# A change to a kernel

A Trainium2 kernel in Tile. Each change is traced through the code before it is run; then its result is given, and at the end why.

## The inputs

From the reference program:

~~~python
kernel_name = 'mk_seq_preln_d2_jaxref_r8_d6b3ec'
~~~

The reference program's inputs, by name, type and shape:

~~~text
L0_attn_x: float32 [2, 1024, 128]
L0_attn_Wq: float32 [16, 64, 128]
L0_attn_bq: float32 [16, 64]
L0_attn_Wk: float32 [16, 64, 128]
L0_attn_bk: float32 [16, 64]
L0_attn_Wv: float32 [16, 64, 128]
L0_attn_bv: float32 [16, 64]
L0_attn_proj: float32 [1024, 128]
L0_ffn_W: float32 [128, 128]
L0_ffn_Wp: float32 [32, 128]
L0_ffn_bp: float32 [32]
L0_ffn_sim: float32 [32, 4]
L0_ffn_temp: float32 [1]
L0_ffn_Wd0: float32 [1, 128]
L0_ffn_Wu0: float32 [128, 1]
L0_ffn_Wd1: float32 [2, 128]
L0_ffn_Wu1: float32 [128, 2]
L0_ffn_Wd2: float32 [4, 128]
L0_ffn_Wu2: float32 [128, 4]
L0_ffn_Wd3: float32 [8, 128]
L0_ffn_Wu3: float32 [128, 8]
L1_attn_W_k: float32 [128, 128]
L1_attn_W_v: float32 [128, 128]
L1_attn_W_o: float32 [128, 128]
L1_ffn_Wr1: float32 [128, 32]
L1_ffn_br1: float32 [32]
L1_ffn_Wr2: float32 [32, 8]
L1_ffn_br2: float32 [8]
L1_ffn_Ws1: float32 [128, 512]
L1_ffn_bs1: float32 [512]
L1_ffn_Ws2: float32 [512, 128]
L1_ffn_bs2: float32 [128]
L1_ffn_We1: float32 [8, 128, 512]
L1_ffn_be1: float32 [8, 512]
L1_ffn_We2: float32 [8, 512, 128]
L1_ffn_be2: float32 [8, 128]
~~~

## The kernel

This version passes the check below. Parts that the changes do not touch are left out, as marked.

~~~python
import math
from contextlib import ExitStack, contextmanager
import concourse.bass as bass
import concourse.tile as tile
from concourse import mybir
from concourse.masks import make_identity
from concourse._compat import with_exitstack
FP = mybir.dt.float32
AF = mybir.ActivationFunctionType
ALU = mybir.AluOpType
AX = mybir.AxisListType
P = 128
EPS = 1e-5
NEG = -1e30
@with_exitstack
def two_layers(ctx: ExitStack, tc: tile.TileContext, a: dict, out: bass.AP):
    nc = tc.nc
    V, S, G, T = nc.vector, nc.scalar, nc.gpsimd, nc.tensor
    B, SEQ, D = a["L0_attn_x"].shape
    H, DH, _ = a["L0_attn_Wq"].shape
    NC = H * DH // P
    NB = SEQ // P
    NT = B * NB
    TOK = B * SEQ
    NG = TOK // 512
    ranks = [a[f"L0_ffn_Wd{i}"].shape[0] for i in range(4)]
    roff = [sum(ranks[:i]) for i in range(4)]
    NR = sum(ranks)
    NP = a["L0_ffn_Wp"].shape[0]
    H1, DK = 16, 8
    NE, _, I = a["L1_ffn_We1"].shape
    NF = I // P
    NH = a["L1_ffn_Wr1"].shape[1]
    const = ctx.enter_context(tc.tile_pool(name="const", bufs=1))
    xnp = ctx.enter_context(tc.tile_pool(name="xnp", bufs=2))
    work = ctx.enter_context(tc.tile_pool(name="work", bufs=3))
    small = ctx.enter_context(tc.tile_pool(name="small", bufs=4))
    banks = {}
    @contextmanager
    def dealt(**tags):
        assert sum(n * size for n, size in tags.values()) == 8
        with tc.tile_pool(name="ps", bufs=1, space=bass.MemoryType.PSUM) as pool:
            banks.update(pool=pool, tags=tags)
            yield
    def bank(tag):
        n, size = banks["tags"][tag]
        return banks["pool"].tile([P, size, 512], FP, tag=tag, name=f"{tag}p", bufs=n)
    def big():
        return bank("big")
    def tr():
        return bank("tr").rearrange("p o (j q) -> p (o j) q", q=P)
    def acc():
        return bank("acc").rearrange("p o (j q) -> p (o j) q", q=P)
    def mm(o, lhsT, rhs, start=True, stop=True):
        T.matmul(o, lhsT=lhsT, rhs=rhs, start=start, stop=stop)
    def bcast(ap, axis, shape):
        return ap.unsqueeze(axis).to_broadcast(list(shape))
    x = const.tile([P, NT, D], FP, name="x")
# ... lines 59 to 62 left out
    ident = const.tile([P, P], FP, name="ident")
    make_identity(nc, ident)
    def rsqrt_parts(y, v, least, op):
        c = small.tile(list(v.shape), FP, tag="rsq", name="rsq")
        def bound():
            V.tensor_scalar(c, v, least, None, op)
        def guess():
            S.activation(y, c, AF.Ln)
            S.activation(y, y, AF.Exp, scale=-0.5)
        def refine():
            V.tensor_tensor(c, c, y, ALU.mult)
            V.tensor_tensor(c, c, y, ALU.mult)
            V.tensor_scalar(c, c, -0.5, 1.5, ALU.mult, ALU.add)
            V.tensor_tensor(y, y, c, ALU.mult)
        return bound, guess, refine
    def rsqrt(*of):
        for part in rsqrt_parts(*of):
            part()
    def layernorm_T():
        xnT = xnp.tile([P, TOK], FP, tag="xnT", name="xnT")
        for g in range(NG):
            mv = small.tile([P, 4, 2], FP, tag="mv", name="mv")
            for j in range(4):
                st = small.tile([P, V.BN_STATS_DIM], FP, tag="st", name="st")
                V.bn_stats(st, x[:, 4 * g + j, :])
                V.bn_aggr(mv[:, j, :], st)
            rstd = small.tile([P, 4], FP, tag="rstd", name="rstd")
            rsqrt(rstd, mv[:, :, 1], EPS, ALU.add)
            t = tr()
            for j in range(4):
                xn = work.tile([P, D], FP, tag="xn", name="xn")
                V.tensor_scalar(
                    xn, x[:, 4 * g + j, :], mv[:, j, 0:1], rstd[:, j : j + 1],
                    ALU.subtract, ALU.mult,
                )
                T.transpose(t[:, j, :], xn, ident)
            V.tensor_copy(xnT[:, bass.ts(g, 512)], t.rearrange("p j q -> p (j q)"))
        return xnT
    def transposed(dst, src):
        n, m = src.shape
        t = tr()
        T.transpose(t[:m, 0, :n], src, ident[:n, :n])
        V.tensor_copy(dst, t[:m, 0, :n])
    wkT = const.tile([P, D], FP, name="wkT")
    m2 = const.tile([P, D], FP, name="m2")
    iota = const.tile([P, 1, NE], FP, name="iota")
    for e in range(NE):
        G.memset(iota[:, :, e : e + 1], float(NE - e))
    wr1 = const.tile([P, NH], FP, name="wr1")
    br1 = const.tile([NH, 1], FP, name="br1")
    wr2 = const.tile([NH, NE], FP, name="wr2")
    br2 = const.tile([P, 1, NE], FP, name="br2")
    be1 = const.tile([P, (NE + 1) * NF], FP, name="be1")
    be2 = const.tile([NE + 1, D], FP, name="be2")
    left = const.tile([P, NT, H1, 32], FP, name="left")
    with ExitStack() as l0:
        wp = l0.enter_context(tc.tile_pool(name="l0w", bufs=1))
        wqkvT = wp.tile([P, 3, H * DH], FP, name="wqkvT")
        RH = SEQ // H
        M2 = H // 2
        assert 2 * DH == P and 2 * RH == P and NC == NB and NB == 8
        proj = wp.tile([P, M2, D], FP, name="proj")
        bvb = wp.tile([P, H * DH], FP, name="bvb")
        bqk = wp.tile([P, 2 * NC], FP, name="bqk")
        mask = wp.tile([P, SEQ], FP, name="mask")
        W = NR + 4 + NP
        wall = wp.tile([P, D + W], FP, name="wall")
        brow = wp.tile([P, 1, W], FP, name="brow")
        wu = wp.tile([P, 2, D], FP, name="wu")
        G.memset(wu, 0.0)
        G.memset(mask, 0.0)
        for r in range(2):
            half = mask[r * DH : (r + 1) * DH, SEQ - P :]
            G.affine_select(
                out=half, in_=half, compare_op=ALU.is_ge, fill=-NEG, base=r,
                pattern=[[-1, P]], channel_multiplier=2,
            )
        qkv = l0.enter_context(tc.tile_pool(name="qkv", bufs=2))
        zp = l0.enter_context(tc.tile_pool(name="zp", bufs=2))
        side = l0.enter_context(tc.tile_pool(name="side", bufs=1))
        early = l0.enter_context(ExitStack())
        early.enter_context(dealt(big=(2, 2), tr=(2, 1), acc=(2, 1)))
        stage = early.enter_context(tc.tile_pool(name="stage", bufs=1))
        nat = []
        for i, k in enumerate("qkv"):
            w = stage.tile([P, NC, D], FP, name=f"nat_{k}")
# ... lines 149 to 151 left out
            )
            nat.append(w)
        bnat = stage.tile([2 * NC, P], FP, name="bnat")
        for i, k in enumerate("qk"):
            nc.gpsimd.dma_start(
                bnat[i * NC : (i + 1) * NC, :],
                a[f"L0_attn_b{k}"].rearrange("(c two) d -> c (two d)", two=2),
            )
        nc.gpsimd.dma_start(bvb, a["L0_attn_bv"].rearrange("h d -> (h d)").partition_broadcast(P))
# ... lines 161 to 166 left out
        for k, src in names.items():
            raw[k] = stage.tile(list(src.shape), FP, name=f"raw_{k}")
            nc.gpsimd.dma_start(raw[k], src)
        raw["wd"] = stage.tile([NR, D], FP, name="raw_wd")
        raw["wu"] = stage.tile([P, P], FP, name="raw_wu")
# ... lines 172 to 179 left out
        simI = stage.tile([NP, 4 + NP], FP, name="simI")
        nc.gpsimd.dma_start(simI[:, :4], a["L0_ffn_sim"])
        bp = stage.tile([NP, 1], FP, name="bp")
        nc.gpsimd.dma_start(bp, a["L0_ffn_bp"].unsqueeze(1))
        temp = stage.tile([P, 1], FP, name="temp")
# ... lines 185 to 189 left out
        raw["be1"] = stage.tile([(NE + 1) * NF, P], FP, name="raw_be1")
        nc.gpsimd.dma_start(raw["be1"][: NE * NF, :], a["L1_ffn_be1"].rearrange("e (f p) -> (e f) p", p=P))
        nc.gpsimd.dma_start(raw["be1"][NE * NF :, :], a["L1_ffn_bs1"].rearrange("(f p) -> f p", p=P))
        nc.gpsimd.dma_start(be2[:NE, :], a["L1_ffn_be2"])
        nc.gpsimd.dma_start(be2[NE:, :], a["L1_ffn_bs2"].unsqueeze(0))
        G.memset(left[:, :, :, DK:].rearrange("p n h k -> p (n h) k"), 0.0)
        G.memset(left.rearrange("p n h k -> p (n h) k")[:, :, DK : DK + 1], 1.0)
        xnT = layernorm_T()
        xn2T = xnp.tile([P, TOK], FP, tag="xnT", name="xn2T")
        for i in range(3):
            for c0 in range(0, NC, 4):
                t = tr()
                for c in range(4):
                    T.transpose(t[:, c, :], nat[i][:, c0 + c, :], ident)
                V.tensor_copy(wqkvT[:, i, c0 * P : (c0 + 4) * P], t.rearrange("p j q -> p (j q)"))
        transposed(bqk, bnat)
        def small_weights():
            sc, dn, pr = D + NR, D, D + NR + 4
            for dst, k in (
                (wall[:, :D], "w"), (wall[:, dn : dn + NR], "wd"), (wall[:, pr : pr + NP], "wp"),
                (wkT, "wk"), (be1, "be1"),
            ):
                transposed(dst, raw[k])
            t = tr()
            T.transpose(t[:, 0, :], raw["wu"], ident)
            for j in range(2):
                V.tensor_copy(wu[j * DH : (j + 1) * DH, j, :], t[j * DH : (j + 1) * DH, 0, :])
            sim = simI[:, :4]
            sq = stage.tile([NP, 4], FP, name="simsq")
            V.tensor_tensor(sq, sim, sim, ALU.mult)
            ones = stage.tile([NP, P], FP, name="ones")
            V.memset(ones, 1.0)
            t = tr()
            mm(t[:, 0, :4], ones, sq)
            colscale = stage.tile([P, 4], FP, name="colscale")
            rsqrt(colscale, t[:, 0, :4], 1e-24, ALU.max)
            V.tensor_scalar(temp, temp, float(math.log(1.0 / 0.01)), None, ALU.min)
            S.activation(temp, temp, AF.Exp)
            V.tensor_scalar(colscale, colscale, temp, None, ALU.mult)
            t = tr()
            mm(t[:, 0, :4], raw["wp"], sim)
            V.tensor_tensor(wall[:, sc : sc + 4], t[:, 0, :4], colscale, ALU.mult)
            V.tensor_copy(simI[:, 4:], ident[:NP, :NP])
            V.tensor_scalar(ones, ones, bp, None, ALU.mult)
            t = tr()
            mm(t[:, 0, : 4 + NP], ones, simI)
            V.memset(brow, 0.0)
            V.tensor_copy(brow[:, 0, NR:], t[:, 0, : 4 + NP])
            V.tensor_tensor(brow[:, 0, NR : NR + 4], brow[:, 0, NR : NR + 4], colscale, ALU.mult)
            wvT = stage.tile([P, D], FP, name="wvT")
            woT = stage.tile([P, D], FP, name="woT")
            transposed(wvT, raw["wv"])
            transposed(woT, raw["wo"])
            bd = stage.tile([P, D], FP, name="bd")
            t = tr()
            mm(t[:, 0, :], wvT, wkT)
            V.tensor_scalar(bd, t[:, 0, :], 1.0 / math.sqrt(DK), None, ALU.mult)
            bd3 = bd.rearrange("p (h k) -> p h k", k=DK)
            G.affine_select(
                out=bd3, in_=bd3, compare_op=ALU.is_ge, fill=0.0, base=0,
                pattern=[[-DK, H1], [0, DK]], channel_multiplier=1,
            )
            G.affine_select(
                out=bd3, in_=bd3, compare_op=ALU.is_ge, fill=0.0, base=DK - 1,
                pattern=[[DK, H1], [0, DK]], channel_multiplier=-1,
            )
            t = tr()
            mm(t[:, 0, :], bd, woT)
            V.tensor_copy(m2, t[:, 0, :])
        SC = 1.0 / math.sqrt(DH)
        def project(unit):
            b, c = divmod(unit["n"], NC)
            q = unit["q"] = qkv.tile([P, NB, 2, DH], FP, tag="q", name="q")
            k = unit["k"] = qkv.tile([P, SEQ], FP, tag="k", name="k")
            v = unit["v"] = qkv.tile([P, NB, P], FP, tag="v", name="v", bufs=3)
            cols = bass.ts(c, P)
            def heads(which, xs):
                t = acc().rearrange("p j q -> p (j q)")
                for hh in range(2):
                    hs = slice(hh * DH, (hh + 1) * DH)
                    mm(t[hs, :], wqkvT[:, which, c * P + hh * DH : c * P + (hh + 1) * DH], xs)
                return t
            def do_q(j, xs):
                t = heads(0, xs)
                S.activation(
                    q[:, 4 * j : 4 * j + 4].rearrange("p i r u -> p i u r"),
                    t.rearrange("p (i u r) -> p i u r", r=2, u=DH),
                    AF.Identity, bias=bqk[:, c : c + 1], scale=-SC,
                )
            def do_k(j, xs):
                t = heads(1, xs)
                S.activation(k[:, bass.ts(j, 512)], t, AF.Identity, bias=bqk[:, NC + c : NC + c + 1])
            def do_v(j, xs):
                t = acc()
                for i in range(4):
                    for half in range(2):
                        hs = slice(half * DH, (half + 1) * DH)
                        mm(t[hs, i, :], xs[:, i * P + half * DH : i * P + (half + 1) * DH], wqkvT[:, 2, cols])
                V.tensor_tensor(
                    v[:, 4 * j : 4 * j + 4, :], t, bcast(bvb[:, cols], 1, [P, 4, P]), ALU.add
                )
            out = []
            for f in (do_q, do_k, do_v):
                for j in range(SEQ // 512):
                    xs = xnT[:, b * SEQ + j * 512 : b * SEQ + (j + 1) * 512]
                    out.append(lambda f=f, j=j, xs=xs: f(j, xs))
            return out
        def scores(it):
            i, unit = it["i"], it["unit"]
            n = (i + 1) * P
            it["sc"] = [bank("sc").rearrange("p c q -> p (c q)")[:, :n] for hh in range(2)]
            for o in range(0, n, 512):
                w = min(512, n - o)
                for hh in range(2):
                    hs = slice(hh * DH, (hh + 1) * DH)
                    mm(
                        it["sc"][hh][:, o : o + w],
                        unit["q"][hs, i].rearrange("p r u -> p (r u)"), unit["k"][hs, o : o + w],
                    )
        def weigh(it):
            n = (it["i"] + 1) * P
            it["sum"] = small.tile([P, 2], FP, tag="sums", name="sums")
            it["p"] = []
            for hh in range(2):
                nmax = small.tile([P, 1], FP, tag="nmax", name="nmax")
                p = pp.tile([P, SEQ], FP, tag=f"p{hh}", name=f"p{hh}")
                V.tensor_tensor_reduce(
                    out=p[:, :n], in0=it["sc"][hh], in1=mask[:, SEQ - n :],
                    scale=1.0, scalar=-NEG, op0=ALU.add, op1=ALU.min, accum_out=nmax,
                )
                S.activation(
                    p[:, :n], p[:, :n], AF.Exp, bias=nmax, scale=-1.0,
                    accum_out=it["sum"][:, hh : hh + 1],
                )
                it["p"].append(p)
        def divide(it):
            n = (it["i"] + 1) * P
            r = small.tile([P, 2], FP, tag="rz", name="rz")
            V.reciprocal(r, it["sum"])
            for hh in range(2):
                p = it["p"][hh]
                G.tensor_scalar(p[:, :n], p[:, :n], r[:, hh : hh + 1], SC, ALU.mult, ALU.mult)
        def flip(it, hh):
            i, g = it["i"], it["i"] // 4
            group = it["group"]
            if i % 4 == 0:
                group["pT", hh] = tp.tile([P, 4 * g + 4, 4, 2, DH], FP, tag=f"pT{g}{hh}", name=f"pT{g}{hh}")
            t = bank("flip").rearrange("p r (j u) -> p r j u", u=DH)
            for j in range(i + 1):
                for r in range(2):
                    rs = slice(r * DH, (r + 1) * DH)
                    T.transpose(t[:, r, j, :], it["p"][hh][rs, bass.ts(j, P)], ident[rs, rs])
            it["t", hh] = t[:, :, : i + 1, :]
        def keep(it, hh):
            i = it["i"]
            copy = (V.tensor_copy, S.copy)[hh]
            copy(
                it["group"]["pT", hh][:, : i + 1, i % 4].rearrange("p j r u -> p r j u"), it["t", hh]
            )
        def attend(group):
            g, unit = group["g"], group["unit"]
            v = unit["v"]
            def head(hh, j0, j1):
                if hh == 0 and j0 == 0:
                    group["z"] = bank("z")[:, 0, :]
                for j in range(j0, j1):
                    i0 = max(0, j - 4 * g)
                    for r in range(2):
                        mm(
                            group["z"][r * DH : (r + 1) * DH, hh * 256 + i0 * DH : (hh + 1) * 256],
                            v[:, j, hh * DH : (hh + 1) * DH],
                            group["pT", hh][:, j, i0:, r, :],
                            start=j == 0, stop=j == 4 * g + 3,
                        )
            def leave():
                zT = unit["zT"]
                V.tensor_copy(
                    zT[:, :, :, 32 * g : 32 * g + 32].rearrange("p m h q -> p h q m"),
                    group["z"].rearrange("p (h q m) -> p h q m", h=2, m=M2),
                )
            half = 2 * g + 2
            return [
                lambda: head(0, 0, half), lambda: head(0, half, 2 * half),
                lambda: head(1, 0, half), lambda: (head(1, half, 2 * half), leave()),
            ]
        def finish(unit):
            o2 = acc()
            n, zT = unit["n"], unit["zT"]
            for m in range(M2):
                for hh in range(2):
                    mm(
                        o2[hh * DH : (hh + 1) * DH, 0, :], zT[:, m, hh, :], proj[:, m, :],
                        start=m == 0, stop=m == M2 - 1,
                    )
            V.tensor_tensor(x[:, n, :], o2[:, 0, :], x[:, n, :], ALU.add)
        def normed(pair):
            n0 = pair["n0"]
            def start():
                mv = pair["mv"] = small.tile([P, 2, 2], FP, tag="mv2", name="mv2")
                for j in range(2):
                    st = small.tile([P, V.BN_STATS_DIM], FP, tag="st", name="st")
                    V.bn_stats(st, x[:, n0 + j, :])
                    V.bn_aggr(mv[:, j, :], st)
                pair["rstd"] = small.tile([P, 2], FP, tag="rstd2", name="rstd2")
                pair["parts"] = rsqrt_parts(pair["rstd"], mv[:, :, 1], EPS, ALU.add)
                pair["parts"][0]()
            def end():
                pair["parts"][2]()
                xn = pair["xn"] = side.tile([P, 2, D], FP, tag="xn2", name="xn2")
                for j in range(2):
                    G.tensor_scalar(
                        xn[:, j, :], x[:, n0 + j, :], pair["mv"][:, j, 0:1], pair["rstd"][:, j : j + 1],
                        ALU.subtract, ALU.mult,
                    )
            return [(no, start), (lambda: pair["parts"][1](), end), (no, no)]
        no = lambda: None
        def turned(xs, dst):
            t = acc()
            for j in range(xs.shape[1]):
                for half in range(2):
                    hs = slice(half * DH, (half + 1) * DH)
                    mm(t[hs, j, :], xs[:, j, hs], ident)
            S.copy(dst, t[:, : xs.shape[1], :].rearrange("p j q -> p (j q)"))
        def tokens(lhsT, rhs, n, tag):
            t = acc().rearrange("p j q -> p (j q)").rearrange("p (t q) -> p t q", t=2)
            for j in range(2):
                for half in range(2):
                    hs = slice(half * DH, (half + 1) * DH)
                    mm(t[hs, j, :n], lhsT(j)[:, hs], rhs(j))
            o = side.tile([P, 2, n], FP, tag=tag, name=tag)
            S.copy(o, t[:, :, :n])
            return o
        s2 = [P, 2, 4]
        def feed_forward(n0):
            pair = {"n0": n0}
            x2 = x[:, n0 : n0 + 2, :]
            def turn():
                xT = pair["xT"] = side.tile([P, 2 * P], FP, tag="xT", name="xT")
                turned(pair["xn"], xT)
            def project():
                pair["o"] = tokens(lambda j: pair["xT"][:, bass.ts(j, P)], lambda j: wall, D + W, "o")
            def split():
                o = pair["o"]
                G.tensor_tensor(x2, x2, o[:, :, :D], ALU.add)
                r = pair["r"] = side.tile([P, 2, W], FP, tag="r", name="r")
                G.tensor_tensor(r, o[:, :, D:], brow.to_broadcast([P, 2, W]), ALU.add)
                p2 = pair["p2"] = side.tile([P, 2, NP], FP, tag="p2", name="p2")
                G.tensor_tensor(p2, r[:, :, NR + 4 :], r[:, :, NR + 4 :], ALU.mult)
            def rank():
                red = pair["red"] = small.tile([P, 2], FP, tag="red2", name="red2")
                V.tensor_reduce(red, pair["p2"], AX.X, ALU.add)
                pair["norm"] = small.tile([P, 2], FP, tag="norm2", name="norm2")
                pair["parts"] = rsqrt_parts(pair["norm"], red, 1e-24, ALU.max)
                pair["parts"][0]()
            def guess():
                pair["parts"][1]()
            def order():
                pair["parts"][2]()
                lg = pair["lg"] = small.tile(s2, FP, tag="lg2", name="lg2")
                V.tensor_tensor(lg, pair["r"][:, :, NR : NR + 4], bcast(pair["norm"], 2, s2), ALU.mult)
                top = small.tile([P, 2], FP, tag="top2", name="top2")
                hot = pair["hot"] = small.tile(s2, FP, tag="hot2", name="hot2")
                V.tensor_reduce(top, lg, AX.X, ALU.max)
                V.tensor_tensor(hot, lg, bcast(top, 2, s2), ALU.is_equal)
                V.tensor_tensor(lg, lg, bcast(top, 2, s2), ALU.subtract)
            def soften():
                S.activation(pair["lg"], pair["lg"], AF.Exp)
            def choose():
                red, hot, lg, r = pair["red"], pair["hot"], pair["lg"], pair["r"]
                V.tensor_tensor(hot, hot, iota[:, :, :4].to_broadcast(s2), ALU.mult)
                V.tensor_reduce(red, hot, AX.X, ALU.max)
                V.tensor_tensor(hot, hot, bcast(red, 2, s2), ALU.is_equal)
                V.tensor_tensor(hot, hot, lg, ALU.mult)
                V.tensor_reduce(red, lg, AX.X, ALU.add)
                V.reciprocal(red, red)
                V.tensor_tensor(hot, hot, bcast(red, 2, s2), ALU.mult)
            def weight():
                hot, r = pair["hot"], pair["r"]
                d = pair["d"] = downs[(n0 // 2) % 2]
                for e in range(4):
                    part = slice(roff[e], roff[e] + ranks[e])
                    V.tensor_tensor(
                        d.rearrange("p (t k) -> p t k", t=2)[:, :, part], r[:, :, part],
                        hot[:, :, e : e + 1].to_broadcast([P, 2, ranks[e]]), ALU.mult,
                    )
            def turn_down():
                dT = pair["dT"] = side.tile([P, P], FP, tag="dT", name="dT")
                turned(pair["d"].unsqueeze(1), dT)
            def up():
                pair["u"] = tokens(lambda j: pair["dT"], lambda j: wu[:, j, :], D, "u")
            def add():
                G.tensor_tensor(x2, x2, pair["u"], ALU.add)
            def turn_again():
                turned(pair["xn"], xn2T[:, n0 * P : (n0 + 2) * P])
            return [
                *normed(pair), (turn, no), (project, split), (no, rank), (guess, order), (soften, choose),
                (no, weight), (turn_down, no), (up, add), *normed(pair), (turn_again, no),
            ]
        downs = [side.tile([P, P], FP, name=f"down{i}") for i in range(2)]
        for d in downs:
            G.memset(d, 0.0)
        units = [{"n": n} for n in range(B * NC)]
        items = []
        for unit in units:
            for g in range(2):
                group = {"g": g, "unit": unit}
                items += [{"unit": unit, "group": group, "i": 4 * g + i} for i in range(4)]
        V.tensor_scalar(bqk[:, :NC], bqk[:, :NC], -SC, None, ALU.mult)
        small_weights()
        early.close()
        pp = l0.enter_context(tc.tile_pool(name="pp", bufs=3))
        tp = l0.enter_context(tc.tile_pool(name="tp", bufs=1))
        l0.enter_context(dealt(sc=(2, 2), flip=(1, 2), z=(1, 1), acc=(1, 1)))
        for piece in project(units[0]):
            piece()
        todo, later, ends, sides = [], [], [], []
        LAG = 2
        order = {
            mybir.EngineType.PE, mybir.EngineType.DVE, mybir.EngineType.Activation, mybir.EngineType.Pool
        }
        l0.enter_context(tc.manual_schedule(engines=order))
        n = 0
        while n < len(items) + LAG or todo or ends or sides:
            it = items[n] if n < len(items) else None
            old = items[n - LAG] if LAG <= n < len(items) + LAG else None
            first, last = sides.pop(0) if sides else (None, None)
            if it and it["i"] == 0:
                u = it["unit"]["n"]
                it["unit"]["zT"] = zp.tile([P, M2, 2, RH], FP, tag="zT", name="zT")
                later = project(units[u + 1]) if u + 1 < len(units) else []
            if old:
                flip(old, 0)
                keep(old, 0)
            if 1 <= n <= len(items):
                divide(items[n - 1])
            if it:
                scores(it)
            if old:
                flip(old, 1)
                keep(old, 1)
            if first:
                first()
            if it:
                weigh(it)
            if todo:
                todo.pop(0)()
            if ends and (not it or it["i"] == 0):
                unit = ends.pop(0)
                finish(unit)
                if unit["n"] % 2:
                    sides += feed_forward(unit["n"] - 1)
            elif later:
                later.pop(0)()
            if last:
                last()
            if old and old["i"] % 4 == 3:
                todo += attend(old["group"])
                if old["i"] == NB - 1:
                    todo[-1] = lambda f=todo[-1], unit=old["unit"]: (f(), ends.append(unit))
            n += 1
    def softmax(l, red, shape):
        V.tensor_reduce(red, l, AX.X, ALU.max)
        V.tensor_tensor(l, l, bcast(red, 2, shape), ALU.subtract)
        S.activation(l, l, AF.Exp)
        V.tensor_reduce(red, l, AX.X, ALU.add)
        V.reciprocal(red, red)
        V.tensor_tensor(l, l, bcast(red, 2, shape), ALU.mult)
    def first_max(hot, top, l, red, shape):
        V.tensor_reduce(top, l, AX.X, ALU.max)
        V.tensor_tensor(hot, l, bcast(top, 2, shape), ALU.is_equal)
        V.tensor_tensor(hot, hot, iota[:, :, : shape[2]].to_broadcast(shape), ALU.mult)
        V.tensor_reduce(red, hot, AX.X, ALU.max)
        V.tensor_tensor(hot, hot, bcast(red, 2, shape), ALU.is_equal)
    late = ctx.enter_context(tc.tile_pool(name="late", bufs=1))
    we1 = late.tile([P, NE + 1, I], FP, name="we1")
    we2 = late.tile([P, NE + 1, NF, D], FP, name="we2")
    with ExitStack() as l1:
        lp = l1.enter_context(tc.tile_pool(name="l1", bufs=1))
        ep = l1.enter_context(tc.tile_pool(name="ep", bufs=3))
        NQ = H1 // 4
        lT = [lp.tile([P, NQ, SEQ], FP, name=f"lT{b}") for b in range(B)]
        rT = [lp.tile([P, NQ, SEQ], FP, name=f"rT{b}") for b in range(B)]
        rights = []
        for i in range(2):
            r = xnp.tile([P, TOK], FP, tag="xnT", name="right1") if i else lp.tile([P, TOK], FP, name="right0")
            r = r.rearrange("p (n h k) -> p n h k", n=4, h=H1)
            flat = r.rearrange("p n h k -> p (n h) k")
            V.memset(flat[:, :, DK:], 0.0)
            V.memset(flat[:, :, DK + 1 : DK + 2], 1.0)
            rights.append(r)
        def prepare(b, c, one, copies):
            n = b * NB + 4 * c
            L, R = left[:, n : n + 4], rights[c]
            flat = lambda side, part: side.rearrange("p n h k -> p (n h) k")[:, :, part]
            def sides():
                qp = one()
                for j in range(4):
                    mm(qp[:, j, :], xn2T[:, bass.ts(n + j, P)], wkT)
                q3 = qp.rearrange("p j (h k) -> p (j h) k", k=DK)
                V.tensor_copy(flat(L, slice(0, DK)), q3)
                (S.mul if copies[1] is S.copy else V.tensor_scalar_mul)(flat(R, slice(0, DK)), q3, 2.0)
                sq = ep.tile([P, 4 * H1, DK], FP, tag="sq", name="sq", bufs=1)
                G.tensor_tensor(sq, flat(L, slice(0, DK)), flat(L, slice(0, DK)), ALU.mult)
                nsq = small.tile([P, 4 * H1], FP, tag="nsq", name="nsq")
                V.tensor_reduce(nsq, sq, AX.X, ALU.add, negate=True)
                V.tensor_copy(flat(L, slice(DK + 1, DK + 2)), nsq.unsqueeze(2))
                copies[1](flat(R, slice(DK, DK + 1)), nsq.unsqueeze(2))
            def turn(g):
                for src, dst, copy in ((L, lT[b], copies[0]), (R, rT[b], copies[1])):
                    t = one()
                    for j in range(4):
                        T.transpose(
                            t[:, j, :], src[:, j, 4 * g : 4 * g + 4, :].rearrange("p h k -> p (h k)"), ident
                        )
                    copy(dst[:, g, c * 512 : (c + 1) * 512], t.rearrange("p j q -> p (j q)"))
            return [sides, *(lambda g=g: turn(g) for g in range(NQ))]
        with dealt(tr=(8, 1)):
            parts = [prepare(0, c, tr, (V.tensor_copy, S.copy)) for c in range(2)]
            for two in zip(*parts):
                for piece in two:
                    piece()
        nc.sync.dma_start(we1[:, :NE, :], a["L1_ffn_We1"].rearrange("e c i -> c e i"))
        nc.sync.dma_start(we1[:, NE, :], a["L1_ffn_Ws1"])
        for e in range(NE):
            nc.sync.dma_start(we2[:, e, :, :], a["L1_ffn_We2"][e].rearrange("(f p) c -> p f c", p=P))
        nc.sync.dma_start(we2[:, NE, :, :], a["L1_ffn_Ws2"].rearrange("(f p) c -> p f c", p=P))
        l1.enter_context(dealt(big=(3, 2), tr=(1, 1), acc=(1, 1)))
        def weigh(it):
            b, g, half, tt = it["at"]
            e = ep.tile([P, 4, 512], FP, tag="e", name="e", bufs=2)
            sc = [big(), big()]
            for h in range(4):
                r = slice(h * 32, (h + 1) * 32)
                mm(sc[h // 2][:, h % 2, :], lT[b][r, g, bass.ts(tt, P)], rT[b][r, g, bass.ts(half, 512)])
            for pr in range(2):
                S.activation(e[:, 2 * pr : 2 * pr + 2, :], sc[pr], AF.Exp, scale=1.0 / math.sqrt(DK))
            it["e"] = e
        state = {}
        def gather(it):
            b, g, half, tt = it["at"]
            if tt == 0:
                state["c"] = acc()
            cps = state["c"].rearrange("p j q -> p (j q)")
            for h in range(4):
                mm(
                    cps[h * 32 : (h + 1) * 32, :], left[:, b * NB + tt, 4 * g + h, :], it["e"][:, h, :],
                    start=tt == 0, stop=tt == NB - 1,
                )
            if tt == NB - 1:
                cs = ep.tile([P, 4, P], FP, tag="cs", name="cs", bufs=2)
                V.tensor_copy(cs, state["c"])
                return cs
            return None
        ctxs = {}
        def settle(it, cs):
            b, g, half, _ = it["at"]
            t = tr()
            for j in range(4):
                T.transpose(t[:, j, :], cs[:, j, :], ident)
            t4 = t.rearrange("p j (h k) -> p (j h) k", k=32)
            r = small.tile([P, 16, 1], FP, tag="rc", name="rc")
            V.reciprocal(r, t4[:, :, DK : DK + 1])
            if g == 0:
                ctxs[b, half] = ep.tile([P, 4, NQ, 4 * DK], FP, tag="ctx", name="ctx", bufs=4)
            cx = ctxs[b, half]
            V.tensor_tensor(
                cx[:, :, g, :].rearrange("p j (h k) -> p j h k", k=DK),
                t.rearrange("p j (h k) -> p j h k", k=32)[:, :, :, :DK],
                r.rearrange("p (j h) o -> p j h o", h=4).to_broadcast([P, 4, 4, DK]),
                ALU.mult,
            )
            if g == NQ - 1:
                t = tr()
                for j in range(4):
                    T.transpose(t[:, j, :], cx[:, j].rearrange("p g k -> p (g k)"), ident)
                cT = ep.tile([P, 4, P], FP, tag="cT", name="cT", bufs=2)
                V.tensor_copy(cT, t)
                o4 = acc()
                for j in range(4):
                    mm(o4[:, j, :], cT[:, j, :], m2)
                n = b * NB + 4 * half
                V.tensor_tensor(x[:, n : n + 4, :], o4, x[:, n : n + 4, :], ALU.add)
        rest = [piece for c in range(2) for piece in prepare(1, c, tr, (V.tensor_copy, V.tensor_copy))]
        items = [
            {"at": (b, g, half, tt)}
            for b in range(B)
            for g in range(NQ)
            for half in range(SEQ // 512)
            for tt in range(NB)
        ]
        done = None
        for n in range(len(items) + 2):
            if n < len(items):
                weigh(items[n])
            if done is not None:
                settle(*done)
                done = None
            elif n >= 8 and n % 4 == 2 and rest:
                rest.pop(0)()
            if 1 <= n <= len(items):
                cs = gather(items[n - 1])
                if cs is not None:
                    done = (items[n - 1], cs)
    with ExitStack() as f1:
        f1.enter_context(dealt(big=(2, 2), tr=(2, 1), acc=(2, 1)))
        fp = f1.enter_context(tc.tile_pool(name="f1", bufs=1))
        xnT = layernorm_T()
        s8 = [P, NT, NE]
        lg = fp.tile(s8, FP, name="lg1")
        for g in range(NG):
            t = acc().rearrange("p j q -> p (j q)")
            mm(t[:NH, :], wr1, xnT[:, bass.ts(g, 512)])
            hT = fp.tile([NH, 512], FP, tag="rh", name="rh", bufs=2)
            V.tensor_scalar(hT, t[:NH, :], br1, 0.0, ALU.add, ALU.max)
            r = tr()
            for j in range(4):
# ... lines 706 to 709 left out
        red = fp.tile([P, NT], FP, name="red1")
        softmax(lg, red, s8)
        hot1 = fp.tile(s8, FP, name="hot1")
        hot2 = fp.tile(s8, FP, name="hot2")
        top1 = fp.tile([P, NT], FP, name="top1")
        top2 = fp.tile([P, NT], FP, name="top2")
# ... lines 716 to 722 left out
        S.activation(top2, top2, AF.Exp, scale=0.5)
# ... lines 724 to 726 left out
        w9 = fp.tile([P, NT, NE + 1], FP, name="w9")
# ... lines 728 to 732 left out
        hidden = f1.enter_context(tc.tile_pool(name="hidden", bufs=2))
        def up(g, e):
            h = hidden.tile([P, NF, 512], FP, tag="h", name="h")
            for f0_ in range(0, NF, 2):
                t = big()
                for f in range(2):
                    mm(t[:, f, :], we1[:, e, bass.ts(f0_ + f, P)], xnT[:, bass.ts(g, 512)])
                    S.activation(
                        h[:, f0_ + f, :], t[:, f, :], AF.Silu,
                        bias=be1[:, e * NF + f0_ + f : e * NF + f0_ + f + 1],
                    )
            return h
        def down(g, e, h):
            n = 4 * g
            o4 = acc()
            if e == NE:
# ... lines 749 to 751 left out
                wt = fp.tile([NE + 1, 4, P], FP, tag="wt", name="wt", bufs=2)
# ... lines 753 to 772 left out
        last = None
# ... lines 774 to 779 left out
_INS = [
# ... lines 781 to 787 left out
def kernel(**inputs):
# ... lines 789 to 795 left out
    for name in _INS:
        v = _np.ascontiguousarray(inputs[name])
        arrays[f"in_{name}_dram"] = v
        args[name] = nc.dram_tensor(
# ... lines 800 to 802 left out
    out = nc.dram_tensor("out_0_dram", shape, _mybir.dt.from_np(_np.dtype("float32")), kind="ExternalOutput").ap()
# ... lines 804 to 808 left out
~~~

## The check

Each version is built for the chip and then run in the instruction-level simulator with its race detector on. The run must end, and the outputs must be finite and agree with the reference within bounds. A version can fail by a data race, a semaphore race, a deadlock, NaN or inf, wrong values, a read of memory that it has not written, or a refusal by the build. The simulator fills memory that was never written with NaN and refuses most reads of bytes that still belong to an earlier tile. Tile gives a tile its slot at its first write; tiles of one tag take their slots in the order in which the code first writes them, while other ready work may be reordered; a deadlock over slots is found when the kernel is built.

## Change 1, to the kernel above

~~~diff
--- before.py
+++ after.py
@@ -114,7 +114,18 @@
     br2 = const.tile([P, 1, NE], FP, name="br2")
     be1 = const.tile([P, (NE + 1) * NF], FP, name="be1")
     be2 = const.tile([NE + 1, D], FP, name="be2")
-    left = const.tile([P, NT, H1, 32], FP, name="left")
+    mid = ctx.enter_context(ExitStack())
+    side = mid.enter_context(tc.tile_pool(name="side", bufs=1))
+    W = NR + 4 + NP
+    wall = side.tile([P, D + W], FP, name="wall")
+    brow = side.tile([P, 1, W], FP, name="brow")
+    wu = side.tile([P, 2, D], FP, name="wu")
+    G.memset(wu, 0.0)
+    downs = [side.tile([P, P], FP, name=f"down{i}") for i in range(2)]
+    for d in downs:
+        G.memset(d, 0.0)
+    sides = []
+    spare = [acc]
     with ExitStack() as l0:
         wp = l0.enter_context(tc.tile_pool(name="l0w", bufs=1))
         wqkvT = wp.tile([P, 3, H * DH], FP, name="wqkvT")
@@ -125,11 +136,6 @@
         bvb = wp.tile([P, H * DH], FP, name="bvb")
         bqk = wp.tile([P, 2 * NC], FP, name="bqk")
         mask = wp.tile([P, SEQ], FP, name="mask")
-        W = NR + 4 + NP
-        wall = wp.tile([P, D + W], FP, name="wall")
-        brow = wp.tile([P, 1, W], FP, name="brow")
-        wu = wp.tile([P, 2, D], FP, name="wu")
-        G.memset(wu, 0.0)
         G.memset(mask, 0.0)
         for r in range(2):
             half = mask[r * DH : (r + 1) * DH, SEQ - P :]
@@ -137,9 +143,8 @@
                 out=half, in_=half, compare_op=ALU.is_ge, fill=-NEG, base=r,
                 pattern=[[-1, P]], channel_multiplier=2,
             )
-        qkv = l0.enter_context(tc.tile_pool(name="qkv", bufs=2))
-        zp = l0.enter_context(tc.tile_pool(name="zp", bufs=2))
-        side = l0.enter_context(tc.tile_pool(name="side", bufs=1))
+        qkv = l0.enter_context(tc.tile_pool(name="qkv", bufs=3))
+        zp = l0.enter_context(tc.tile_pool(name="zp", bufs=3))
         early = l0.enter_context(ExitStack())
         early.enter_context(dealt(big=(2, 2), tr=(2, 1), acc=(2, 1)))
         stage = early.enter_context(tc.tile_pool(name="stage", bufs=1))
@@ -192,8 +197,6 @@
         nc.gpsimd.dma_start(raw["be1"][NE * NF :, :], a["L1_ffn_bs1"].rearrange("(f p) -> f p", p=P))
         nc.gpsimd.dma_start(be2[:NE, :], a["L1_ffn_be2"])
         nc.gpsimd.dma_start(be2[NE:, :], a["L1_ffn_bs2"].unsqueeze(0))
-        G.memset(left[:, :, :, DK:].rearrange("p n h k -> p (n h) k"), 0.0)
-        G.memset(left.rearrange("p n h k -> p (n h) k")[:, :, DK : DK + 1], 1.0)
         xnT = layernorm_T()
         xn2T = xnp.tile([P, TOK], FP, tag="xnT", name="xn2T")
         for i in range(3):
@@ -261,7 +264,7 @@
             b, c = divmod(unit["n"], NC)
             q = unit["q"] = qkv.tile([P, NB, 2, DH], FP, tag="q", name="q")
             k = unit["k"] = qkv.tile([P, SEQ], FP, tag="k", name="k")
-            v = unit["v"] = qkv.tile([P, NB, P], FP, tag="v", name="v", bufs=3)
+            v = unit["v"] = qkv.tile([P, NB, P], FP, tag="v", name="v", bufs=4)
             cols = bass.ts(c, P)
             def heads(which, xs):
                 t = acc().rearrange("p j q -> p (j q)")
@@ -306,7 +309,7 @@
                         it["sc"][hh][:, o : o + w],
                         unit["q"][hs, i].rearrange("p r u -> p (r u)"), unit["k"][hs, o : o + w],
                     )
-        def weigh(it):
+        def weigh(it, between):
             n = (it["i"] + 1) * P
             it["sum"] = small.tile([P, 2], FP, tag="sums", name="sums")
             it["p"] = []
@@ -322,6 +325,8 @@
                     accum_out=it["sum"][:, hh : hh + 1],
                 )
                 it["p"].append(p)
+                if hh == 0:
+                    between()
         def divide(it):
             n = (it["i"] + 1) * P
             r = small.tile([P, 2], FP, tag="rz", name="rz")
@@ -330,10 +335,10 @@
                 p = it["p"][hh]
                 G.tensor_scalar(p[:, :n], p[:, :n], r[:, hh : hh + 1], SC, ALU.mult, ALU.mult)
         def flip(it, hh):
-            i, g = it["i"], it["i"] // 4
+            i, g = it["i"], it["i"] // 2
             group = it["group"]
-            if i % 4 == 0:
-                group["pT", hh] = tp.tile([P, 4 * g + 4, 4, 2, DH], FP, tag=f"pT{g}{hh}", name=f"pT{g}{hh}")
+            if i % 2 == 0:
+                group["pT", hh] = tp.tile([P, 2 * g + 2, 2, 2, DH], FP, tag=f"pT{g}{hh}", name=f"pT{g}{hh}")
             t = bank("flip").rearrange("p r (j u) -> p r j u", u=DH)
             for j in range(i + 1):
                 for r in range(2):
@@ -344,34 +349,33 @@
             i = it["i"]
             copy = (V.tensor_copy, S.copy)[hh]
             copy(
-                it["group"]["pT", hh][:, : i + 1, i % 4].rearrange("p j r u -> p r j u"), it["t", hh]
+                it["group"]["pT", hh][:, : i + 1, i % 2].rearrange("p j r u -> p r j u"), it["t", hh]
             )
         def attend(group):
             g, unit = group["g"], group["unit"]
             v = unit["v"]
-            def head(hh, j0, j1):
-                if hh == 0 and j0 == 0:
-                    group["z"] = bank("z")[:, 0, :]
-                for j in range(j0, j1):
-                    i0 = max(0, j - 4 * g)
+            z = zs[:, 256 * (g // 2) : 256 * (g // 2) + 256]
+            def head(hh):
+                for j in range(2 * g + 2):
+                    i0 = max(0, j - 2 * g)
                     for r in range(2):
                         mm(
-                            group["z"][r * DH : (r + 1) * DH, hh * 256 + i0 * DH : (hh + 1) * 256],
+                            z[r * DH : (r + 1) * DH, hh * P + i0 * DH : (hh + 1) * P],
                             v[:, j, hh * DH : (hh + 1) * DH],
                             group["pT", hh][:, j, i0:, r, :],
-                            start=j == 0, stop=j == 4 * g + 3,
+                            start=j == 0, stop=j == 2 * g + 1,
                         )
             def leave():
                 zT = unit["zT"]
                 V.tensor_copy(
-                    zT[:, :, :, 32 * g : 32 * g + 32].rearrange("p m h q -> p h q m"),
-                    group["z"].rearrange("p (h q m) -> p h q m", h=2, m=M2),
+                    zT[:, :, :, 16 * g : 16 * g + 16].rearrange("p m h q -> p h q m"),
+                    z.rearrange("p (h q m) -> p h q m", h=2, m=M2),
                 )
-            half = 2 * g + 2
-            return [
-                lambda: head(0, 0, half), lambda: head(0, half, 2 * half),
-                lambda: head(1, 0, half), lambda: (head(1, half, 2 * half), leave()),
-            ]
+                if g == 3:
+                    ends.append(unit)
+            if g < 2:
+                return [lambda: (head(0), head(1), leave())]
+            return [lambda: head(0), lambda: (head(1), leave())]
         def finish(unit):
             o2 = acc()
             n, zT = unit["n"], unit["zT"]
@@ -404,14 +408,14 @@
             return [(no, start), (lambda: pair["parts"][1](), end), (no, no)]
         no = lambda: None
         def turned(xs, dst):
-            t = acc()
+            t = spare[0]()
             for j in range(xs.shape[1]):
                 for half in range(2):
                     hs = slice(half * DH, (half + 1) * DH)
                     mm(t[hs, j, :], xs[:, j, hs], ident)
             S.copy(dst, t[:, : xs.shape[1], :].rearrange("p j q -> p (j q)"))
         def tokens(lhsT, rhs, n, tag):
-            t = acc().rearrange("p j q -> p (j q)").rearrange("p (t q) -> p t q", t=2)
+            t = spare[0]().rearrange("p j q -> p (j q)").rearrange("p (t q) -> p t q", t=2)
             for j in range(2):
                 for half in range(2):
                     hs = slice(half * DH, (half + 1) * DH)
@@ -485,15 +489,17 @@
                 *normed(pair), (turn, no), (project, split), (no, rank), (guess, order), (soften, choose),
                 (no, weight), (turn_down, no), (up, add), *normed(pair), (turn_again, no),
             ]
-        downs = [side.tile([P, P], FP, name=f"down{i}") for i in range(2)]
-        for d in downs:
-            G.memset(d, 0.0)
         units = [{"n": n} for n in range(B * NC)]
+        for unit in units:
+            groups = [{"g": g, "unit": unit} for g in range(NB // 2)]
+            unit["items"] = [{"unit": unit, "group": groups[i // 2], "i": i} for i in range(NB)]
         items = []
-        for unit in units:
-            for g in range(2):
-                group = {"g": g, "unit": unit}
-                items += [{"unit": unit, "group": group, "i": 4 * g + i} for i in range(4)]
+        for n in range(-1, len(units)):
+            for i in range(4):
+                if n >= 0:
+                    items.append(units[n]["items"][4 + i])
+                if n + 1 < len(units):
+                    items.append(units[n + 1]["items"][i])
         V.tensor_scalar(bqk[:, :NC], bqk[:, :NC], -SC, None, ALU.mult)
         small_weights()
         early.close()
@@ -502,26 +508,25 @@
         l0.enter_context(dealt(sc=(2, 2), flip=(1, 2), z=(1, 1), acc=(1, 1)))
         for piece in project(units[0]):
             piece()
-        todo, later, ends, sides = [], [], [], []
+        zs = bank("z")[:, 0, :]
+        longs, shorts, later, ends = [], [], [], []
         LAG = 2
         order = {
             mybir.EngineType.PE, mybir.EngineType.DVE, mybir.EngineType.Activation, mybir.EngineType.Pool
         }
         l0.enter_context(tc.manual_schedule(engines=order))
         n = 0
-        while n < len(items) + LAG or todo or ends or sides:
+        while n < len(items) + LAG or longs or shorts or ends:
             it = items[n] if n < len(items) else None
             old = items[n - LAG] if LAG <= n < len(items) + LAG else None
             first, last = sides.pop(0) if sides else (None, None)
             if it and it["i"] == 0:
                 u = it["unit"]["n"]
                 it["unit"]["zT"] = zp.tile([P, M2, 2, RH], FP, tag="zT", name="zT")
-                later = project(units[u + 1]) if u + 1 < len(units) else []
+                later += project(units[u + 1]) if u + 1 < len(units) else []
             if old:
                 flip(old, 0)
                 keep(old, 0)
-            if 1 <= n <= len(items):
-                divide(items[n - 1])
             if it:
                 scores(it)
             if old:
@@ -530,22 +535,24 @@
             if first:
                 first()
             if it:
-                weigh(it)
-            if todo:
-                todo.pop(0)()
-            if ends and (not it or it["i"] == 0):
+                weigh(it, lambda: divide(items[n - 1]) if n else None)
+            elif n == len(items):
+                divide(items[n - 1])
+            if shorts and (not it or it["i"] >= 4):
+                shorts.pop(0)()
+            if longs and (not it or it["i"] < 4 or it["unit"] is units[-1]):
+                longs.pop(0)()
+            if ends and (not it or it["i"] == 2 or it["unit"] is units[-1]):
                 unit = ends.pop(0)
                 finish(unit)
                 if unit["n"] % 2:
                     sides += feed_forward(unit["n"] - 1)
-            elif later:
+            elif later and not (it and it["i"] == 5):
                 later.pop(0)()
             if last:
                 last()
-            if old and old["i"] % 4 == 3:
-                todo += attend(old["group"])
-                if old["i"] == NB - 1:
-                    todo[-1] = lambda f=todo[-1], unit=old["unit"]: (f(), ends.append(unit))
+            if old and old["i"] % 2:
+                (longs if old["i"] >= 4 else shorts).extend(attend(old["group"]))
             n += 1
     def softmax(l, red, shape):
         V.tensor_reduce(red, l, AX.X, ALU.max)
@@ -560,6 +567,11 @@
         V.tensor_tensor(hot, hot, iota[:, :, : shape[2]].to_broadcast(shape), ALU.mult)
         V.tensor_reduce(red, hot, AX.X, ALU.max)
         V.tensor_tensor(hot, hot, bcast(red, 2, shape), ALU.is_equal)
+    spare[0] = tr
+    def aside():
+        first, last = sides.pop(0)
+        first()
+        last()
     late = ctx.enter_context(tc.tile_pool(name="late", bufs=1))
     we1 = late.tile([P, NE + 1, I], FP, name="we1")
     we2 = late.tile([P, NE + 1, NF, D], FP, name="we2")
@@ -567,19 +579,20 @@
         lp = l1.enter_context(tc.tile_pool(name="l1", bufs=1))
         ep = l1.enter_context(tc.tile_pool(name="ep", bufs=3))
         NQ = H1 // 4
+        left = lp.tile([P, NT, H1, 32], FP, name="left")
+        for b in range(B):
+            flat = left[:, b * NB : (b + 1) * NB].rearrange("p n h k -> p (n h) k")
+            G.memset(flat[:, :, DK:], 0.0)
+            G.memset(flat[:, :, DK : DK + 1], 1.0)
         lT = [lp.tile([P, NQ, SEQ], FP, name=f"lT{b}") for b in range(B)]
         rT = [lp.tile([P, NQ, SEQ], FP, name=f"rT{b}") for b in range(B)]
-        rights = []
-        for i in range(2):
-            r = xnp.tile([P, TOK], FP, tag="xnT", name="right1") if i else lp.tile([P, TOK], FP, name="right0")
-            r = r.rearrange("p (n h k) -> p n h k", n=4, h=H1)
-            flat = r.rearrange("p n h k -> p (n h) k")
-            V.memset(flat[:, :, DK:], 0.0)
-            V.memset(flat[:, :, DK + 1 : DK + 2], 1.0)
-            rights.append(r)
+        right = xnp.tile([P, TOK], FP, tag="xnT", name="right").rearrange("p (n h k) -> p n h k", n=4, h=H1)
+        flat = right.rearrange("p n h k -> p (n h) k")
+        V.memset(flat[:, :, DK:], 0.0)
+        V.memset(flat[:, :, DK + 1 : DK + 2], 1.0)
         def prepare(b, c, one, copies):
             n = b * NB + 4 * c
-            L, R = left[:, n : n + 4], rights[c]
+            L, R = left[:, n : n + 4], right
             flat = lambda side, part: side.rearrange("p n h k -> p (n h) k")[:, :, part]
             def sides():
                 qp = one()
@@ -588,7 +601,7 @@
                 q3 = qp.rearrange("p j (h k) -> p (j h) k", k=DK)
                 V.tensor_copy(flat(L, slice(0, DK)), q3)
                 (S.mul if copies[1] is S.copy else V.tensor_scalar_mul)(flat(R, slice(0, DK)), q3, 2.0)
-                sq = ep.tile([P, 4 * H1, DK], FP, tag="sq", name="sq", bufs=1)
+                sq = ep.tile([P, 4 * H1, DK], FP, tag="cs", name="sq", bufs=2)
                 G.tensor_tensor(sq, flat(L, slice(0, DK)), flat(L, slice(0, DK)), ALU.mult)
                 nsq = small.tile([P, 4 * H1], FP, tag="nsq", name="nsq")
                 V.tensor_reduce(nsq, sq, AX.X, ALU.add, negate=True)
@@ -604,10 +617,11 @@
                     copy(dst[:, g, c * 512 : (c + 1) * 512], t.rearrange("p j q -> p (j q)"))
             return [sides, *(lambda g=g: turn(g) for g in range(NQ))]
         with dealt(tr=(8, 1)):
-            parts = [prepare(0, c, tr, (V.tensor_copy, S.copy)) for c in range(2)]
-            for two in zip(*parts):
-                for piece in two:
+            for c in range(2):
+                for piece in prepare(0, c, tr, (V.tensor_copy, S.copy)):
                     piece()
+                    if sides:
+                        aside()
         nc.sync.dma_start(we1[:, :NE, :], a["L1_ffn_We1"].rearrange("e c i -> c e i"))
         nc.sync.dma_start(we1[:, NE, :], a["L1_ffn_Ws1"])
         for e in range(NE):
@@ -650,7 +664,7 @@
             r = small.tile([P, 16, 1], FP, tag="rc", name="rc")
             V.reciprocal(r, t4[:, :, DK : DK + 1])
             if g == 0:
-                ctxs[b, half] = ep.tile([P, 4, NQ, 4 * DK], FP, tag="ctx", name="ctx", bufs=4)
+                ctxs[b, half] = ep.tile([P, 4, NQ, 4 * DK], FP, tag="ctx", name="ctx", bufs=3)
             cx = ctxs[b, half]
             V.tensor_tensor(
                 cx[:, :, g, :].rearrange("p j (h k) -> p j h k", k=DK),
@@ -684,7 +698,9 @@
             if done is not None:
                 settle(*done)
                 done = None
-            elif n >= 8 and n % 4 == 2 and rest:
+            elif sides:
+                aside()
+            elif n % 3 == 2 and rest:
                 rest.pop(0)()
             if 1 <= n <= len(items):
                 cs = gather(items[n - 1])
~~~

### Trace

1. Hunks in order.
 - `left` leaves `const`. A `side` pool opens under `mid`, holding `wall`, `brow`, `wu`, `downs`. `spare` is new, and `sides` moves up.
 - `qkv` and `zp` go to 3 buffers, `v` to 4. The `left` memsets move.
 - `weigh` takes `between`, and `divide` runs inside it.
 - `flip`, `keep`, `attend` use groups of two items, with pT tags g 0..3. One PSUM tile `zs` is split into two 256-column halves.
 - `turned` and `tokens` take `spare[0]()`.
 - `items` interleaves the long half of one unit with the short half of the next. The loop has `longs`, `shorts`, and new conditions.
 - `aside` drains `sides` after l0.
 - In l1, `left` sits in `lp`, one `right` replaces two, `sq` shares tag `cs`, `ctx` drops to 3, and the pieces run in a new order.

2. Sizes. The asserts give DH=64, H=16, SEQ=1024, NC=NB=8, RH=64, M2=8. Taking B=2 and D=128 gives 16 units, 128 items, TOK=2048. Positions: u0 items 0..3 at 0..3; after that, unit n's item 4+i at 4+8n+2i and unit n+1's item i at 5+8n+2i. u15's long items are at 124..127.

3. Is each probability tile divided before its flip? Trip n calls `divide(items[n - 1])` between the two heads of `weigh(n)`; item n-1 flips at trip n+1. At n=128, `it` is None and `elif n == len(items)` divides item 127, which flips at 129. At n=0 the lambda does nothing. With 3 `p` buffers, item n reuses item n-3's slot, last read by the flip at n-1. Ordered.

4. pT indexing. The tile is `[P, 2*g+2, 2, 2, DH]`. For even i, `keep` writes j up to 2g, leaving `[j=2g+1, 0]` unwritten. `attend` has i0=1 at j=2g+1, so that hole is never read. Output columns `hh*P + i0*64 : (hh+1)*P` match (2-i0)*64 columns of rhs.

5. pT slots have one buffer under a fixed engine order, so a late reader could deadlock.
 - Unit m=n+1, g0: appended at 9+8n, popped at 10+8n (i=7). The next unit writes this tag at 15+8n.
 - g1: appended at 13+8n, popped at 14+8n; next write 19+8n.
 - Unit n, g2: appended 8+8n, popped 9+8n and 11+8n; next write 14+8n.
 - g3: appended 12+8n, popped 13+8n and 15+8n; next write 18+8n.
 - Tail: u14 g3 is appended at 124 and popped at 125 and 126 by the `units[-1]` clause; u15 writes pT3 at 128. u15 g3 pops at 130 and 131.
 Every old reader precedes the new writer.

6. Can a `start` in one half of `zs` ruin an accumulation in the other half? The Trainium skill's PSUM page says `first_mm` clears bits over the whole bank in the quadrants written, not data. A `head` call runs its entire j loop, start to stop, as one piece, so no group is open when another starts. r=0 and r=1 use different quadrants. A short piece between the two long heads leaves the finished long columns' data intact. The halves are 0..255 for g 0,1 and 256..511 for g 2,3. `leave` reads z as h=2, q=16, m=8 into `16*g:16*g+16`; four groups fill RH=64. As for a collision of PE writes with the DVE read in this bank: it is one tile, and Tile serializes same-bank pairs of engines within a tensor.

7. Projections. `later` gains six pieces at each unit's i=0, in the order q,q,k,k,v,v. A steady window runs 5+8(u-1)..12+8(u-1): i=5 is skipped and the i=2 trip may finish a unit, leaving exactly six pops before the next unit's `scores`. The first window, trips 0..4, gives only five. Is u1 short then? The missing piece is the second v; `scores` at 5 needs only q and k. That piece pops at 5 (`later +=` keeps it), and u1's v is first read at 10. u2 then gets 7..12, with no finish yet due at 9: six.

8. Slots of q, k, v, zT. Unit u's q is last read at 10+8u, and unit u+3 writes it from 13+8u. v is last read at 15+8u, with its fourth successor at 21+8u or later. zT is written from 2+8u, finished at 17+8u, and reused by u+3 at about 26+8u. All clear.

9. Leftover `sides`. A feed-forward has 15 pairs. Unit 13 finishes at 119; unit 15 at 131, where the loop ends with about 4+15 pairs queued. Ten run in the `tr=(8,1)` block after the ten pieces, and nine follow in trips 0..8. Pieces of b=0 read xn2T tiles 0..7, written long before. Pieces of b=1 read tiles 8..15, and `elif n % 3 == 2 and rest` is reached only once `sides` is empty. They land on 11,14,20,...,38,44 (17 and 41 are settles), before b=1's first item at 64. The inner `def sides()` is local to `prepare`, so `aside` still sees the list.

10. `spare[0] = tr` is set before the first `aside`. Would `acc` have been occupied there? In the `tr=(8,1)` block there is no `acc` at all; in the l1 loop yes, by `state["c"]` in trips 2 to 8, but `tr` is used and each tile is evacuated in its own piece.

11. The single `right`: `sides` then four `turn`s complete for c=0 before c=1 in both places, and the constant columns survive since only columns 0..8 are rewritten. Its xnT slot is free after the projections; xn2T keeps the other until `rest` ends. `sq` has the shape size of `cs`, 512 words, consumed in its piece. `ctx` with 3: (1,1) needs (0,0), which is finished at g=3. `left` gets its zeros and ones from Pool before `prepare` fills it.

12. Space. l0 loses 32 KiB of `left` and 8 of pT, gains 12 of qkv and 4 of zT. l1 moves `left` at no cost, saves 8+2+2 KiB and keeps `side`. `tokens` needs D+W ≤ 256, so W ≤ 128 and `side` is at most 1+0.5+1+1+1+1+2+1+0.5+0.5+1 = 10.5 KiB. The change is negative. f1 trades 32 for 10.5. No phase grows.

13. Weighing. `down` and `kernel` are partly omitted, but untouched. No step found a fault. The riskiest new access is the shared `zs` bank; it closes because each `head` runs `start=j == 0` through `stop=j == 2 * g + 1` as one uninterrupted piece. The forecast is a pass, with residual risk in exact slot and bank handling of the builder.

Verdict before the run: it passes the check (chance of passing: 87 in 100).

### Result

The version passed the check. It also gave the right result on a Trainium2 chip.

## Why change 1 passed

A near version deadlocked:

~~~text
DeadlockException: Deadlock detected!
Tile flipp_8464 (needed by I-8465, InstMatmult from kernel.py::346) is waiting for a slot of tag 'flip' of pool 'ps' (bufs=1); all of that tag's slots are held by flipp_8447.
Tile pT30_8446 (needed by I-8462, InstTensorCopy from kernel.py::351) is waiting for a slot of tag 'pT30' (without tag= or offset=, a tile's tag is its name) of pool 'tp' (bufs=1); all of that tag's slots are held by pT30_8090.
If the tiles on a line above must be live at the same time, raise bufs= for their tag or give some of them another tag.
  line 820, in kernel: with _tile.TileContext(nc) as tc:
~~~

From that version to this one:

~~~diff
--- before.py
+++ after.py
@@ -541,7 +541,7 @@
             if shorts and (not it or it["i"] >= 4):
                 shorts.pop(0)()
-            if longs and (not it or it["i"] < 4):
+            if longs and (not it or it["i"] < 4 or it["unit"] is units[-1]):
                 longs.pop(0)()
-            if ends and (not it or it["i"] == 2):
+            if ends and (not it or it["i"] == 2 or it["unit"] is units[-1]):
                 unit = ends.pop(0)
                 finish(unit)
~~~

The tightest place is the end of the schedule. `pT{g}{hh}` has one buffer, and the engine order is fixed by `manual_schedule`, so the old group must be read before the next unit writes its tag. Unit 14's item 7 sits at position 122, so its g3 pieces join `longs` at the end of trip 124. Trips 124 to 127 are all long items of unit 15, where `it["i"] < 4` is false. Unit 15's item 6 is at 126, so `flip` and `keep` write pT3 at trip 128.

With `or it["unit"] is units[-1]` on the `longs` test, the two pieces run at 125 and 126. Without it, the first pop is at trip 128, after that trip's `flip` and `keep`. The near version's message fits: the copy into `pT30_8446` waits for `pT30_8090`, and the matmul for `flipp_8464` waits for `flipp_8447`, which that copy would free. The readers of `pT30_8090` are likely the `head` matmuls queued later on the same engine; the message does not name them.

The rule comes from the code and the message: in a fixed order, a slot's last reader must precede its next writer if the reader's engine is held up, directly or through another slot, behind that write. The same clause on `ends` is not needed to break this cycle (not run separately).

The trace in hindsight. Step 5 decided it: it ran the tail, named the `units[-1]` clause and placed the pops at 125 and 126 before the write at 128, exactly where the near version deadlocked. Step 9's counts hold: trip 119 carries unit 15's item 1, so the `units[-1]` clause on `ends` lets unit 13 finish in the trip of its `leave`; trip 120 pops the last pair queued at 105, and the eleven pops at 121 to 131 leave 4+15. Step 8's "finished at 17+8u" is false for the last three units, which finish at 119, 126 and 131 (the first two by the same clause, the last by `not it`); that is earlier, so its conclusion stands. The pass settles step 13's doubt about the shared bank, and the chip run gave the right result too.

To carry over. When a manually ordered, interleaved loop defers reads of single-buffered tiles to chosen trips, run the last units by hand: where the interleaving stops, check that every deferred read still precedes the next write of its tag.
